# A change to a kernel

A Trainium2 kernel in raw Bass. Each change is traced through the code before it is run; then its result is given, and at the end why.

## The inputs

From the reference program:

~~~python
kernel_name = 'mk_adaln_ffn_d2_seqx_r2_0e5e32'
~~~

The reference program's inputs, by name, type and shape:

~~~text
x: float32 [32, 128, 1024]
itok_B_1_198: int32 [32]
itok_B_0_6: int32 [32]
L0_cond_weights: float32 [200, 128, 128]
L0_ffn_gate_w: float32 [64, 1024]
L0_ffn_wg: float32 [64, 1024, 384]
L0_ffn_wu: float32 [64, 1024, 384]
L0_ffn_wd: float32 [64, 384, 1024]
L1_cond_W: float32 [1024, 1024]
L1_cond_A: float32 [8, 16, 1024]
L1_cond_Bm: float32 [8, 1024, 16]
L1_cond_scalings: float32 [8]
L1_ffn_base_w: float32 [1024, 1024]
L1_ffn_base_b: float32 [1024]
L1_ffn_router_w: float32 [8, 1024]
L1_ffn_router_b: float32 [8]
L1_ffn_lora_A: float32 [8, 1024, 16]
L1_ffn_lora_B: float32 [8, 16, 1024]
~~~

## The kernel

This version passes the check below. Parts that the changes do not touch are left out, as marked.

~~~python
from contextlib import ExitStack
import concourse.bass as bass
from concourse import mybir
F32 = mybir.dt.float32
F32R = mybir.dt.float32r
BF16 = mybir.dt.bfloat16
I32 = mybir.dt.int32
ALU = mybir.AluOpType
ACT = mybir.ActivationFunctionType
AX_X = mybir.AxisListType.X
P = 128
NB = 32
D = 1024
E = 64
I = 384
CAP = 256
TOK = NB * P
NA = 8
R = 16
NX = D + NA + NA * R
CG = [(0, 384), (384, 768), (768, NX)]
UN = 1536
NRAW = 4
NHL = 8
NY = 4
NS = 3
FILL = 4
NB0 = 9
ZMIN = -87.8
class Count:
    def __init__(self, eng, sem):
        self.eng, self.sem, self.n = eng, sem, 0
    def mark(self, ins):
        self.n += 1
        ins.then_inc(self.sem, 1)
        return self.n
    def link(self, ins):
        self.eng.wait_ge(self.sem, self.mark(ins))
def adaln_ffn_kernel(nc, x, cond, adap, w0, gate_w, wg, wu, wd, W, A, Bm, scal,
# ... lines 40 to 43 left out
    yd = nc.dram_tensor("yd", (TOK + 2 * P, D), F32, kind="Internal").ap()
    yd4 = yd.rearrange("t (f s) -> (t f) s", f=4)
    wdr = nc.dram_tensor("wdr", (TOK + 2 * P, E), F32, kind="Internal").ap()
    acc = nc.dram_tensor("accd", (TOK + 2 * P, D), F32, kind="Internal").ap()
    tab = nc.dram_tensor("tabd", (E * NB + 1, P), F32, kind="Internal").ap()
    tab_v = tab[0:E * NB, :].rearrange("(e i) t -> i e t", i=NB)
    with ExitStack() as ctx:
        def sb(name, shape, dt, stack=None):
            return (stack or ctx).enter_context(nc.sbuf_tensor(name, shape, dt))
        def sem(name):
            return ctx.enter_context(nc.semaphore(name))
        ps = ctx.enter_context(nc.psum_tensor("ps", [P, 8, 512], F32))
        def bank(b, a=0, z=512, p=P):
            return ps[0:p, b, a:z]
        ident = sb("ident", [P, P], F32)
# ... lines 59 to 71 left out
        laR = sb("laR", [P, 8, NA, R], F32)
        bmR = sb("bmR", [P, 8, NA, R], F32)
# ... lines 74 to 88 left out
        G = sb("G", [P, 2, 2, P], F32, moe)
        Gj = sb("Gj", [P, 2, P], F32, moe)
        cnt = sb("cnt", [P, 2], F32, moe)
        HR = sb("HR", [P, NHL, UN], F32R, moe)
        LR = sb("LR", [P, NHL, UN], F32R, moe)
# ... lines 94 to 123 left out
        XR = sb("XR", [P, 2, 4, 8, 32], F32, moe)
        XH = sb("XH", [P, 2, 2, 8, P], F32R, moe)
        XL = sb("XL", [P, 2, 2, 8, P], F32R, moe)
        moe.close()
        x1 = sb("x1", [P, 6, D], F32)
        MH = sb("MH", [P, 9, NX], F32R)
        ML = sb("ML", [P, 9, NX], F32R)
        pre = ExitStack()
        WL = sb("WL", [P, 2, 8, P], F32R, pre)
        WH = sb("WH", [P, 2, 8, P], F32R, pre)
        BH = sb("BH", [P, 8, NX], F32R, pre)
        BL = sb("BL", [P, 8, NX], F32R, pre)
        pre.close()
        ar, lb = x1[:, 4, :], x1[:, 5, :]
        def wr(k):
            return x1[:, 2 + k % 2, :].rearrange("p (q d) -> p q d", q=8)
        xTH = sb("xTH", [P, 2, 8, 2 * P], F32R)
        xTL = sb("xTL", [P, 2, 8, 2 * P], F32R)
        ATH = sb("ATH", [P, 8, P], F32R)
        ATL = sb("ATL", [P, 8, P], F32R)
        lbH = sb("lbH", [P, D], F32R)
        lbL = sb("lbL", [P, D], F32R)
        bias = sb("bias", [P, D], F32)
        rb = sb("rb", [P, NA], F32)
        xaH = sb("xaH", [P, 2, 2 * P], F32R)
        xaL = sb("xaL", [P, 2, 2 * P], F32R)
        lg2 = sb("lg2", [P, NA], F32)
        mx2 = sb("mx2", [P, 1], F32)
        z2 = sb("z2", [P, 14], F32)
        t8 = sb("t8", [P, 8], F32)
        zr2 = sb("zr2", [P, 14], F32)
        e2 = sb("e2", [P, 2, NA], F32)
        g2 = sb("g2", [P, NA], F32)
        sm2 = sb("sm2", [P, 2], F32)
# ... lines 158 to 172 left out
        WG = [(b, b + 1) for b in range(4)] + [(b, b + 7) for b in range(4, NB, 7)]
# ... lines 174 to 188 left out
        d_bw = [sem(f"d_bw{i}") for i in range(5)]
        d_wr = [sem(f"d_wr{i}") for i in range(2)]
        s_bf, s_bh, s_bl, s_wh, s_wl = sem("s_bf"), sem("s_bh"), sem("s_bl"), sem("s_wh"), sem("s_wl")
        s_m, s_mh, s_ml = sem("s_m"), sem("s_mh"), sem("s_ml")
        d_ab, d_bi = sem("d_ab"), sem("d_bi")
        d_x1 = [sem(f"d_x1{i}") for i in range(6)]
        d_o = [sem(f"d_o{i}") for i in range(3)]
        s_at, s_ath, s_atl, s_lbh, s_lbl = sem("s_at"), sem("s_ath"), sem("s_atl"), sem("s_lbh"), sem("s_lbl")
        s_xf, s_xh, s_xl = sem("s_xf"), sem("s_xh"), sem("s_xl")
        s_xa, s_xah, s_xal = sem("s_xa"), sem("s_xah"), sem("s_xal")
        s_mm, s_z2, s_e2, s_mg, s_mt, s_mth, s_mtl = [sem(n) for n in ("s_mm", "s_z2", "s_e2", "s_mg", "s_mt", "s_mth", "s_mtl")]
        s_lo, s_fin, s_pb, s_pad = sem("s_lo"), sem("s_fin"), sem("s_pb"), sem("s_pad")
        units, pos = [], {}
        def stream(kinds, e):
            for k in kinds:
                pos[(k, e)] = len(units)
                units.append((k, e))
# ... lines 206 to 210 left out
        def unit_src(n):
            k, e = units[n]
            h = 0 if k[1] == "A" else UN
            if k[0] == "d":
                v = wd[e].rearrange("(p j) h -> p (j h)", j=3)
            else:
                v = (wg if k[0] == "g" else wu)[e].rearrange("(p k) i -> p (k i)", k=8)
            return v[:, h:h + UN]
        def wait_retired(eng, n):
            k, e = units[n]
            if k[0] == "d":
                eng.wait_ge(s_dn, 4 * (e + 1))
            else:
                eng.wait_ge(s_k, 2 * e + (1 if k[1] == "A" else 2))
        SB = [0, 1, 4, 5]
        TB = [3, 4, 5, 6]
        fq = {}
        for e in range(2):
            fq[("i", e)] = len(fq)
        for e in range(E):
            if e + 2 < E:
                fq[("i", e + 2)] = len(fq)
            for c in range(2):
                fq[("h", e, c)] = len(fq)
        def bcast(ap1, n):
            return ap1.rearrange("(a n) -> a n", a=1).to_broadcast([P, n])
        block = ctx.enter_context(nc.Block())
        @block.sync
        def _(eng):
# ... lines 240 to 245 left out
            def load_unit(n):
                if n >= NRAW:
                    eng.wait_ge(s_L, n - NRAW + 1)
                eng.dma_start(raw[:, n % NRAW, :], unit_src(n)).then_inc(d_raw[n % NRAW], 16)
            for i in range(NB + 1):
# ... lines 251 to 256 left out
                if i == 20:
                    eng.wait_ge(s_zr, 1)
                    for c in range(2):
                        r0 = TOK + c * P
                        for q in range(4):
                            eng.dma_start(yd[r0:r0 + P, q * 256:(q + 1) * 256], zrow[:, :]).then_inc(d_z, 16)
                            eng.dma_start(acc[r0:r0 + P, q * 256:(q + 1) * 256], zrow[:, 0:256]).then_inc(d_z, 16)
                        eng.dma_start(wdr[r0:r0 + P, :], zrow[:, 0:E]).then_inc(d_z, 16)
                    eng.dma_start(tab[E * NB:E * NB + 1, :], zrow[0:1, 0:P]).then_inc(d_z, 16)
                if i >= 1 and (i - 1) % 4 < NS:
                    j = i - 1
                    eng.wait_ge(d_x[j % 4], 16 * (j // 4 + 1))
                    eng.dma_start(acc[j * P:(j + 1) * P, :], xt[:, j % 4, :]).then_inc(d_as[j % 4], 16)
            rest = [i for i in range(NB) if i % 4 >= NS]
            def fill(n):
                i = rest[n]
                if n >= 2:
                    eng.wait_ge(d_ad[n % 2], 16 * (n // 2))
                eng.dma_start(acc[i * P:(i + 1) * P, :], x_r[i * P:(i + 1) * P, :]).then_inc(d_ad[n % 2], 16)
            for n in range(len(units)):
                if n < NRAW:
# ... lines 278 to 287 left out
                    with nc.allow_non_contiguous_dma(reason="64-byte rows"):
                        eng.dma_start(laR[:, :, e, :],
                                      lora_A[e].rearrange("(q p) r -> p q r", p=P)).then_inc(d_la, 16)
                        eng.dma_start(bmR[:, :, e, :],
                                      Bm[e].rearrange("(q p) r -> p q r", p=P)).then_inc(d_la, 16)
            def load_w(k):
                eng.dma_start(wr(k), W.rearrange("(q p) d -> p q d", p=P)[:, :, k * P:(k + 1) * P])\
                   .then_inc(d_wr[k % 2], 16)
            def load_b(j):
                if j >= 4:
                    eng.wait_ge(s_bf, 2 * j - 5)
                eng.dma_start(x1[:, SB[j % 4], :], base_w[j * P:(j + 1) * P, :]).then_inc(d_bw[j % 4], 16)
            eng.wait_ge(s_L, len(units) - 2)
            eng.dma_start(x1[0:NA, 2, :], router_w).then_inc(d_bw[4], 16)
            load_b(0)
            load_b(1)
# ... lines 304 to 311 left out
            eng.wait_ge(s_bf, 17)
            eng.dma_start(ar, A.rearrange("a r d -> (a r) d")).then_inc(d_ab, 16)
            eng.dma_start(lb, lora_B.rearrange("e r d -> (e r) d")).then_inc(d_ab, 16)
            for k in range(2, 8):
                eng.wait_ge(s_wl, k - 1)
                load_w(k)
            def load_x(t):
                eng.dma_start(x1[:, t % 6, :], acc[t * P:(t + 1) * P, :]).then_inc(d_x1[t % 6], 16)
            eng.wait_ge(d_sc, 32 * E)
            eng.wait_ge(s_bf, 17)
            load_x(0)
            load_x(1)
            eng.wait_ge(s_wl, 8)
            load_x(2)
            load_x(3)
            eng.wait_ge(s_m, 9)
            eng.dma_start(bias[:, :], bcast(base_b, D)).then_inc(d_bi, 16)
            eng.dma_start(rb[:, :], bcast(router_b, NA)).then_inc(d_bi, 16)
            eng.wait_ge(s_at, 2)
            eng.wait_ge(s_lbl, 1)
            for t in range(4, NB + 6):
                if t >= 6:
                    eng.wait_ge(s_fin, 2 * (t - 5))
                    eng.dma_start(out_r[(t - 6) * P:(t - 5) * P, :], osb[:, t % 3, :]).then_inc(d_o[t % 3], 16)
                if t < NB:
                    eng.dma_start(x1[:, t % 6, :], acc[t * P:(t + 1) * P, :]).then_inc(d_x1[t % 6], 16)
            for s in range(3):
                eng.wait_ge(d_o[s], 16 * len(range(s, NB, 3)))
        @block.gpsimd
        def _(eng):
            ch = Count(eng, s_pc)
            eng.memset(ident[:, :], 0.0)
            eng.memset(ones[:, :], 1.0)
# ... lines 345 to 366 left out
            def gather_tab(e):
                if e == 0:
                    for s in range(4):
                        eng.wait_ge(d_ts[s], 16 * (NB // 4))
                    eng.wait_ge(d_z, 16 * 19)
                    eng.wait_ge(s_idx, 1)
                if e >= 2:
                    eng.wait_ge(s_tok, 2 * (e - 1))
                for c in range(2):
                    eng.indirect_dma_start(G[:, e % 2, c, :], None, tab,
                                           bass.IndirectOffsetOnAxis(ap=rowi[:, c * E + e:c * E + e + 1], axis=0))\
                       .then_inc(d_g[e % 2], 16)
# ... lines 379 to 394 left out
            def gather_w(e):
                if e >= 2:
                    eng.wait_ge(s_wc, e - 1)
                else:
                    eng.wait_ge(d_wy, 16 * NB // 4)
                for c in range(2):
                    eng.indirect_dma_start(Wg[:, e % 2, c, :], None, wdr,
                                           bass.IndirectOffsetOnAxis(ap=toki[:, c * E + e:c * E + e + 1], axis=0))\
                       .then_inc(d_wg[e % 2], 16)
            def scatter(e):
                if e >= 1:
                    eng.wait_ge(d_sc, 32 * e)
                else:
                    for s in range(2):
                        eng.wait_ge(d_ad[s], 16 * ((4 - NS) * (NB // 4) // 2))
                for c in range(2):
                    eng.wait_ge(s_out, 4 * e + 2 * c + 2)
                    eng.indirect_dma_start(acc, bass.IndirectOffsetOnAxis(ap=toki[:, c * E + e:c * E + e + 1], axis=0),
                                           ot[:, c, :], None, compute_op=ALU.add).then_inc(d_sc, 16)
            gather_tab(0)
            gather_tab(1)
# ... lines 416 to 426 left out
                if e >= 1:
                    scatter(e - 1)
            eng.wait_ge(d_sc, 32 * E)
            eng.wait_ge(d_bi, 32)
            for t in range(NB):
                eng.wait_ge(d_x1[t % 6], 16 * (t // 6 + 1))
                eng.wait_ge(s_xf, 2 * (t + 1))
                eng.tensor_tensor(x1[:, t % 6, :], x1[:, t % 6, :], bias[:, :], ALU.add).then_inc(s_pb, 1)
        @block.tensor
        def _(eng):
            eng.wait_ge(s_cst, 1)
            eng.wait_ge(s_gwp, 1)
            for k in range(8):
                mm = eng.transpose(bank(4, k * E, (k + 1) * E), gwp[:, k * P:(k + 1) * P], ident[0:E, 0:E])
            mm.then_inc(s_gt, 1)
            def condition(i):
                g = wgroup[i]
                eng.wait_ge(d_w[g], 16 * (WG[g][1] - WG[g][0]))
                eng.wait_ge(d_x[i % 4], 16 * (i // 4 + 1))
                for h in range(2):
                    if i:
                        eng.wait_ge(s_yr, 2 * i - 1 + h)
                    eng.matmul(bank(h), wall[:, i % 16, :], xt[:, i % 4, h * 512:(h + 1) * 512],
                               start=True, stop=True).then_inc(s_Y, 1)
            def turn(i):
                eng.wait_ge(s_yr, 2 * i + 2)
                for f in range(2):
                    n = 2 * i + f
                    if n >= 2:
                        eng.wait_ge(s_yT, n - 1)
                    for q in range(4):
                        k = 4 * f + q
                        mm = eng.transpose(bank(2 + f, q * P, (q + 1) * P), yrow[:, i % NY, k * P:(k + 1) * P],
                                           ident[:, :])
                    mm.then_inc(s_T, 1)
            def logits(i):
                if i == 0:
                    eng.wait_ge(s_gte, 1)
                eng.wait_ge(s_yT, 2 * i + 2)
                if i >= 2:
                    eng.wait_ge(s_lgc, i - 1)
                for k in range(8):
                    mm = eng.matmul(bank(4 + i % 2, 0, E), yT[:, i % 2, k, :], gT[:, k, 0:E], start=(k == 0), stop=(k == 7))
                mm.then_inc(s_lg, 1)
            def counts(i):
                eng.wait_ge(s_mask, 2 * i + 2)
                if i >= 2:
                    eng.wait_ge(s_cte, i - 1)
                b = 6 + i % 2
                eng.matmul(bank(b, 0, P, E), mask[:, i % 4, :], tri[:, :], start=True, stop=(i == 0))
                if i:
                    eng.matmul(bank(b, 0, P, E), macc[:, (i - 1) % 4, :], ones[:, :], start=False, stop=True)
                eng.matmul(bank(b, P, P + E), ones[:, :], macc[:, i % 4, :], start=True, stop=True)\
                   .then_inc(s_cum, 1)
# ... lines 481 to 489 left out
            def repeat(e):
                q = fq[("i", e)]
                if q >= 2:
                    eng.wait_ge(s_fl, q - 1)
                else:
                    eng.wait_ge(s_cte, NB)
                eng.wait_ge(s_tok, 2 * e + 2)
                eng.matmul(bank(6 + q % 2, 0, 8), rep[:, :], tokq[:, e % 4, :], start=True, stop=True)\
                   .then_inc(s_f, 1)
            def turn_h(e, c):
                q = fq[("h", e, c)]
                eng.wait_ge(s_fl, q - 1)
                eng.wait_ge(s_hp, 2 * e + c + 1)
                for j in range(3):
                    mm = eng.transpose(bank(6 + q % 2, j * P, (j + 1) * P), prod[:, c, j, :], ident[:, :])
                mm.then_inc(s_f, 1)
# ... lines 506 to 547 left out
            def turn_b(n):
# ... lines 549 to 554 left out
                else:
# ... lines 556 to 559 left out
                    for r in range(4):
                        q = 4 * f + r
                        mm = eng.transpose(bank(n % 4, r * P, (r + 1) * P), x1[:, SB[j % 4], q * P:(q + 1) * P],
                                           ident[:, :])
                mm.then_inc(s_bf, 1)
            repeat(0)
            repeat(1)
# ... lines 567 to 578 left out
            for k in range(9):
                eng.wait_ge(s_wl, k + 1)
                if k >= 2:
                    eng.wait_ge(s_ml, k - 1)
                if k == 1:
                    eng.wait_ge(s_out, 4 * E)
                if k == 8:
                    eng.wait_ge(s_fl, len(fq))
                    eng.wait_ge(d_ab, 32)
                    for f in range(2):
                        for r in range(4):
                            q = 4 * f + r
                            mm = eng.transpose(bank(6 + f, r * P, (r + 1) * P), ar[:, q * P:(q + 1) * P], ident[:, :])
                        mm.then_inc(s_at, 1)
                b0 = 3 * (k % 2)
                for q in range(8):
                    for m, (X, Y) in enumerate([(WH, BH), (WH, BL), (WL, BH)]):
                        for g, (a, z) in enumerate(CG):
                            mm = eng.matmul(bank(b0 + g, 0, z - a), X[:, k % 2, q, :], Y[:, q, a:z],
                                            start=(q == 0 and m == 0), stop=(q == 7 and m == 2))
                mm.then_inc(s_m, 1)
            def turn_t(t, f):
                n = 2 * t + f
                if f == 0:
                    eng.wait_ge(d_x1[t % 6], 16 * (t // 6 + 1))
                if n == 3:
                    eng.wait_ge(s_atl, 1)
                elif n > 3:
                    eng.wait_ge(s_xl, n)
                else:
                    eng.wait_ge(s_ml, 8)
                for r in range(4):
                    k = 4 * f + r
                    mm = eng.transpose(bank(TB[min(n, 3)], r * P, (r + 1) * P), x1[:, t % 6, k * P:(k + 1) * P],
                                       ident[:, :])
                mm.then_inc(s_xf, 1)
            def adapter(g):
                eng.wait_ge(s_xl, 4 * (g + 1))
                if g:
                    eng.wait_ge(s_xal, 2 * g)
                    eng.wait_ge(s_mtl, 2 * g - 1)
                else:
                    eng.wait_ge(s_atl, 2)
                for k in range(8):
                    for m, (X, Y) in enumerate([(ATH, xTH), (ATH, xTL), (ATL, xTH)]):
                        mm = eng.matmul(bank(7, 0, 256), X[:, k, :], Y[:, g % 2, k, :],
                                        start=(k == 0 and m == 0), stop=(k == 7 and m == 2))
                mm.then_inc(s_xa, 1)
            def turn_m(t):
                eng.wait_ge(s_mg, t + 1)
                eng.wait_ge(s_xal, 2 * min((t + 1) // 2 + 1, NB // 2))
                if t:
                    eng.wait_ge(s_mtl, t)
                eng.transpose(bank(7, 256, 384), mg[:, :], ident[:, :]).then_inc(s_mt, 1)
            def lora(t):
                eng.wait_ge(s_mtl, t + 1)
                b0 = 3 * (t % 2)
                for m, (X, Y) in enumerate([(mgH, lbH), (mgH, lbL), (mgL, lbH)]):
                    for g, (a, z) in enumerate(CG):
                        z = min(z, D)
                        mm = eng.matmul(bank(b0 + g, 0, z - a), X[:, :], Y[:, a:z], start=False, stop=(m == 2),
                                        skip_group_check=True)
                mm.then_inc(s_lo, 1)
            for t in range(2):
                for f in range(2):
                    turn_t(t, f)
            adapter(0)
            for t in range(NB):
                g, o = t // 2, (t % 2) * P
                if t >= 2:
                    eng.wait_ge(s_fin, 2 * (t - 1))
                else:
                    eng.wait_ge(s_ml, 9)
                if t == 0:
                    eng.wait_ge(s_lbl, 1)
                b0 = 3 * (t % 2)
                for k in range(9):
# ... lines 656 to 661 left out
                    for m, (X, Y) in enumerate(ops):
                        for n, (a, z) in enumerate(CG):
                            mm = eng.matmul(bank(b0 + n, 0, z - a), X, Y[:, k, a:z],
                                            start=(k == 0 and m == 0), stop=(k == 8 and m == 2))
                    if k == 8:
                        mm.then_inc(s_mm, 1)
                    if k in (2, 5) and t + 2 < NB:
                        turn_t(t + 2, (k - 2) // 3)
                    if k == 3 and t:
                        turn_m(t - 1)
                    if k == 6 and t:
                        lora(t - 1)
                if t % 2 and t + 1 < NB:
                    adapter(g + 1)
# ... lines 676 to 678 left out
        def _(eng):
            def evac_y(i):
                if i >= NY:
                    eng.wait_ge(d_ys[i % NY], 16 * (i // NY))
                    eng.wait_ge(s_T, 2 * (i - NY) + 2)
                for h in range(2):
                    eng.wait_ge(s_Y, 2 * i + h + 1)
                    eng.activation(yrow[:, i % NY, :].rearrange("q (f j a) -> q f a j", f=4, j=8)[:, 2 * h:2 * h + 2],
                                   bank(h).rearrange("q (f a j) -> q f a j", f=2, j=8), ACT.Copy).then_inc(s_yr, 1)
            def store_y(i):
                eng.wait_ge(s_yr, 2 * i + 2)
                eng.dma_start(yd[i * P:(i + 1) * P, :], yrow[:, i % NY, :]).then_inc(d_ys[i % NY], 16)
            def copy_l(i):
                eng.wait_ge(s_lg, i + 1)
                if i >= 4:
                    eng.wait_ge(s_z, i - 3)
                eng.activation(lgs[:, i % 4, :], bank(4 + i % 2, 0, E), ACT.Copy).then_inc(s_lgc, 1)
            def exps(i):
                eng.wait_ge(s_z, i + 1)
                eng.activation(eb[:, i % 4, :], zz[:, i % 4, :], ACT.Exp).then_inc(s_e, 1)
            def copy_c(i):
                eng.wait_ge(s_cum, i + 1)
                if i >= 4:
                    eng.wait_ge(d_ts[i % 4], 16 * (i // 4))
                    eng.wait_ge(s_cb, i - 3)
                eng.activation(ct[:, i % 4, :], bank(6 + i % 2, 0, P, E), ACT.Copy)
                eng.activation(cb[:, i % 4, :], bank(6 + i % 2, P, P + E), ACT.Copy).then_inc(s_cte, 1)
            def store_c(i):
                eng.wait_ge(s_cte, i + 1)
                eng.dma_start(tab_v[i], ct[:, i % 4, :]).then_inc(d_ts[i % 4], 16)
            def store_w(i):
                eng.wait_ge(s_wy, i + 1)
                a = i - 3
                eng.dma_start(wdr[a * P:(i + 1) * P, :].rearrange("(b q) e -> q b e", q=P),
                              wy[:, a:i + 1, :]).then_inc(d_wy, 16)
# ... lines 714 to 728 left out
            def split(k, e):
                n = pos[(k, e)]
                eng.wait_ge(d_raw[n % NRAW], 16 * (n // NRAW + 1))
                if n >= NHL:
                    wait_retired(eng, n - NHL)
                eng.activation(HR[:, (n + 2) % NHL, :], raw[:, n % NRAW, :], ACT.Copy).then_inc(s_H, 1)
            def high_x(e, c):
                eng.wait_ge(s_vt, 2 * e + c + 1)
                eng.activation(XH[:, e % 2, c, :, :].rearrange("p j (q t) -> p q j t", q=4), XR[:, c, :, :, :],
                               ACT.Copy).then_inc(s_vh, 1)
            def high_h(e, c):
                q = fq[("h", e, c)]
                eng.wait_ge(s_f, q + 1)
                eng.activation(hH[:, c, :, :], bank(6 + q % 2, 0, I), ACT.Copy).then_inc(s_fh, 1)
            def silu(e, c):
                eng.wait_ge(s_k, 2 * e + 2)
                if e:
                    eng.wait_ge(s_hp, 2 * (e - 1) + c + 1)
                eng.activation(sil[:, c, :], bank(2 * c, 0, I), ACT.Silu).then_inc(s_sl, 1)
            def result(e, c, h):
                if e:
                    eng.wait_ge(d_sc, 32 * e)
                eng.wait_ge(s_wc, e + 1)
                eng.wait_ge(s_dn, 4 * e + 2 * c + h + 1)
                eng.activation(ot[:, c, h * 512:(h + 1) * 512], bank(4 + h), ACT.Copy,
                               scale=wcol[:, c * E + e:c * E + e + 1]).then_inc(s_out, 1)
# ... lines 755 to 758 left out
            def high_b(n):
                eng.wait_ge(s_bf, n + 1)
                if n == 0:
                    eng.activation(BH[:, :, D:D + NA], bank(0, 0, 64).rearrange("p (q a) -> p q a", q=8), ACT.Copy)\
                       .then_inc(s_bh, 1)
                else:
                    j, f = divmod(n - 1, 2)
                    eng.activation(BH[:, 4 * f:4 * f + 4, j * P:(j + 1) * P],
                                   bank(n % 4).rearrange("p (q n) -> p q n", q=4), ACT.Copy).then_inc(s_bh, 1)
# ... lines 768 to 796 left out
                    result(e - 1, 1, 1)
            for n in range(NB0, 17):
                high_b(n)
            eng.wait_ge(s_dn, 4 * E)
            def high_w(k):
                if k < 8:
                    eng.wait_ge(d_wr[k % 2], 16 * (k // 2 + 1))
                    src = wr(k)
                else:
                    src = bmR[:, :, :, :].rearrange("p q a r -> p q (a r)")
                if k >= 2:
                    eng.wait_ge(s_m, k - 1)
                eng.activation(WH[:, k % 2, :, :], src, ACT.Copy).then_inc(s_wh, 1)
            def high_m(k):
                eng.wait_ge(s_m, k + 1)
                b0 = 3 * (k % 2)
                eng.activation(MH[:, k, 0:768].rearrange("p (g n) -> p g n", g=2), ps[:, b0:b0 + 2, 0:384], ACT.Copy)
                eng.activation(MH[:, k, 768:NX], bank(b0 + 2, 0, NX - 768), ACT.Copy).then_inc(s_mh, 1)
            high_w(0)
            high_w(1)
            eng.wait_ge(d_sc, 32 * E)
            for k in range(9):
                high_m(k)
                if k + 2 < 9:
                    high_w(k + 2)
            eng.wait_ge(d_ab, 32)
            for f in range(2):
                eng.wait_ge(s_at, f + 1)
                eng.activation(ATH[:, 4 * f:4 * f + 4, :], bank(6 + f), ACT.Copy).then_inc(s_ath, 1)
            def high_t(t, f):
                eng.wait_ge(s_xf, 2 * t + f + 1)
                g, o = t // 2, (t % 2) * P
                eng.activation(xTH[:, g % 2, 4 * f:4 * f + 4, o:o + P],
                               bank(TB[min(2 * t + f, 3)]).rearrange("p (k n) -> p k n", k=4),
                               ACT.Copy).then_inc(s_xh, 1)
            def high_a(g):
                eng.wait_ge(s_xa, g + 1)
                for o in range(2):
                    b = 2 * g + o
                    eng.activation(xaH[:, g % 2, o * P:(o + 1) * P], bank(7, o * P, (o + 1) * P), ACT.Copy,
                                   scale=mk[:, b:b + 1]).then_inc(s_xah, 1)
            def exp2(t):
                eng.wait_ge(s_z2, t + 1)
                if t >= 2:
                    eng.wait_ge(s_mg, t - 1)
                eng.activation(e2[:, t % 2, :], z2[:, 0:NA], ACT.Exp).then_inc(s_e2, 1)
            def high_g(t):
                eng.wait_ge(s_mt, t + 1)
                if t:
                    eng.wait_ge(s_lo, t)
                eng.activation(mgH[:, :], bank(7, 256, 384), ACT.Copy).then_inc(s_mth, 1)
            for t in range(2):
                for f in range(2):
                    high_t(t, f)
            eng.activation(lbH[:, :], lb, ACT.Copy).then_inc(s_lbh, 1)
            high_a(0)
            for t in range(NB):
                if t:
                    exp2(t - 1)
                if t + 2 < NB:
                    high_t(t + 2, 0)
                if t:
                    high_g(t - 1)
                if t + 2 < NB:
                    high_t(t + 2, 1)
                if t % 2 and t + 1 < NB:
                    high_a(t // 2 + 1)
            exp2(NB - 1)
            high_g(NB - 1)
        @block.vector
        def _(eng):
# ... lines 868 to 880 left out
            for f in range(4):
                mm = eng.tensor_copy(gwp.rearrange("e (f j a) -> e f j a", f=4, j=8)[:, f],
                                     gw.rearrange("e (f a j) -> e f j a", f=4, j=8)[:, f])
            mm.then_inc(s_gwp, 1)
            eng.wait_ge(s_gt, 1)
            eng.tensor_copy(gT[:, :, 0:E], bank(4).rearrange("p (k e) -> p k e", k=8)).then_inc(s_gte, 1)
# ... lines 887 to 890 left out
            def evac_t(i, f):
                eng.wait_ge(s_T, 2 * i + f + 1)
                if i >= 2:
                    eng.wait_ge(s_lg, i - 1)
                eng.tensor_copy(yT[:, i % 2, 4 * f:4 * f + 4, :], bank(2 + f)).then_inc(s_yT, 1)
            seen = {}
            def top(i):
                eng.wait_ge(s_lgc, i + 1)
                seen["m", i] = ch.mark(eng.max(m8[:, i % 4, :], lgs[:, i % 4, :]))
            def shift(i):
                eng.wait_ge(s_dv, seen["m", i])
                b = i % 4
                eng.tensor_scalar(z8[:, b, :], m8[:, b, :], m8[:, b, 0:1], ZMIN, ALU.subtract, ALU.max)
                eng.tensor_scalar(zz[:, b, :], lgs[:, b, :], m8[:, b, 0:1], ZMIN, ALU.subtract, ALU.max)\
                   .then_inc(s_z, 1)
            def choose(i):
                eng.wait_ge(s_z, i + 1)
                b = i % 4
                seen["r", i] = ch.mark(eng.match_replace(zr[:, b, :], z8[:, b, :], zz[:, b, :], 1.0))
            def marks(i):
                eng.wait_ge(s_dv, seen["r", i])
                b = i % 4
                if i >= 4:
                    eng.wait_ge(s_cum, i - 2)
                eng.tensor_scalar(mask[:, b, :], zr[:, b, :], 0.5, None, ALU.is_ge).then_inc(s_mask, 1)
                if i:
                    eng.wait_ge(s_mask, 2 * i)
                    eng.scalar_tensor_tensor(macc[:, b, :], zr[:, b, :], 0.5, macc[:, (i - 1) % 4, :],
                                             ALU.is_ge, ALU.add).then_inc(s_mask, 1)
                else:
                    eng.tensor_scalar(macc[:, 0, :], zr[:, 0, :], 0.5, None, ALU.is_ge).then_inc(s_mask, 1)
            def weigh(i):
                b = i % 4
                eng.wait_ge(s_e, i + 1)
                seen["w", i] = ch.mark(eng.scalar_tensor_tensor(
                    wm[:, b, :], zr[:, b, :], 0.5, eb[:, b, :], ALU.is_ge, ALU.mult, accum_out=sm[:, b:b + 1]))
            def invert(i):
                eng.wait_ge(s_dv, seen["w", i])
                b = i % 4
                seen["c", i] = ch.mark(eng.reciprocal(rc[:, b:b + 1], sm[:, b:b + 1]))
            def share(i):
                eng.wait_ge(s_dv, seen["c", i])
                b = i % 4
                eng.tensor_scalar(wy[:, i, :], wm[:, b, :], rc[:, b:b + 1], None, ALU.mult).then_inc(s_wy, 1)
            def tiles(i):
                eng.wait_ge(s_cte, i + 1)
                if i:
                    eng.wait_ge(s_cb, i)
                eng.scalar_tensor_tensor(tacc[:, 0, :], cb[:, i % 4, :], slot[:, 0:1], tacc[:, 0, :],
                                         ALU.is_le, ALU.add)
                eng.scalar_tensor_tensor(tacc[:, 1, :], cb[:, i % 4, :], slot[:, 1:2], tacc[:, 1, :],
                                         ALU.is_le, ALU.add).then_inc(s_cb, 1)
# ... lines 943 to 969 left out
            def split(k, e):
                n = pos[(k, e)]
                eng.wait_ge(s_H, n + 1)
                eng.tensor_tensor(LR[:, (n + 2) % NHL, :], raw[:, n % NRAW, :], HR[:, (n + 2) % NHL, :].bitcast(F32),
                                  ALU.subtract).then_inc(s_L, 1)
            def turn_x(e, c):
                eng.wait_ge(d_xg[c], 64 * (e + 1))
                if e:
                    eng.wait_ge(s_vl, 2 * (e - 1) + c + 1)
                eng.transpose(XR[:, c, :, :, :].rearrange("p q j t -> p (q j t)"),
                              Xg[:, c, :, :].rearrange("p q s -> p (q s)")).then_inc(s_vt, 1)
            def low_x(e, c):
                eng.wait_ge(s_vh, 2 * e + c + 1)
                eng.tensor_tensor(XL[:, e % 2, c, :, :].rearrange("p j (q t) -> p q j t", q=4), XR[:, c, :, :, :],
                                  XH[:, e % 2, c, :, :].rearrange("p j (q t) -> p q j t", q=4).bitcast(F32),
                                  ALU.subtract).then_inc(s_vl, 1)
            def index(e):
                q = fq[("i", e)]
                eng.wait_ge(s_f, q + 1)
                eng.tensor_scalar(idx4[:, e % 4, :], bank(6 + q % 2, 0, 8), 4.0, f4[:, 0:1], ALU.mult, ALU.add)\
                   .then_inc(s_i4, 1)
                eng.wait_ge(s_i4, e + 1)
                eng.engine_nop().then_inc(s_fl, 1)
            def low_h(e, c):
                q = fq[("h", e, c)]
                eng.wait_ge(s_fh, 2 * e + c + 1)
                eng.tensor_tensor(hL[:, c, :, :].rearrange("p k n -> p (k n)"), bank(6 + q % 2, 0, I),
                                  hH[:, c, :, :].rearrange("p k n -> p (k n)").bitcast(F32),
                                  ALU.subtract).then_inc(s_fl, 1)
            def product(e, c):
                eng.wait_ge(s_sl, 2 * e + c + 1)
                if e:
                    eng.wait_ge(s_f, fq[("h", e - 1, c)] + 1)
                eng.tensor_tensor(prod[:, c, :, :].rearrange("q j p -> q p j"),
                                  sil[:, c, :].rearrange("q (p j) -> q p j", j=3),
                                  bank(2 * c + 1, 0, I).rearrange("q (p j) -> q p j", j=3),
                                  ALU.mult).then_inc(s_hp, 1)
# ... lines 1007 to 1021 left out
            def column(e):
                eng.wait_ge(d_wg[e % 2], 32 * (e // 2 + 1))
                eng.tensor_copy(wcol[:, :].rearrange("p (c e) -> p c e", c=2)[:, :, e], Wg[:, e % 2, :, e])\
                   .then_inc(s_wc, 1)
# ... lines 1026 to 1067 left out
            eng.tensor_tensor(BL[:, :, D + NA:NX], laR[:, :, :, :].rearrange("p q a r -> p q (a r)"),
                              BH[:, :, D + NA:NX].bitcast(F32), ALU.subtract).then_inc(s_bl, 1)
            for n in range(17):
                eng.wait_ge(s_bh, n + 2)
# ... lines 1072 to 1080 left out
            def low_w(k):
                eng.wait_ge(s_wh, k + 1)
                src = wr(k) if k < 8 else bmR[:, :, :, :].rearrange("p q a r -> p q (a r)")
                eng.tensor_tensor(WL[:, k % 2, :, :], src, WH[:, k % 2, :, :].bitcast(F32), ALU.subtract)\
                   .then_inc(s_wl, 1)
            def low_m(k):
                eng.wait_ge(s_mh, k + 1)
                b0 = 3 * (k % 2)
                eng.tensor_tensor(ML[:, k, 0:768].rearrange("p (g n) -> p g n", g=2), ps[:, b0:b0 + 2, 0:384],
                                  MH[:, k, 0:768].rearrange("p (g n) -> p g n", g=2).bitcast(F32), ALU.subtract)
                eng.tensor_tensor(ML[:, k, 768:NX], bank(b0 + 2, 0, NX - 768), MH[:, k, 768:NX].bitcast(F32),
                                  ALU.subtract).then_inc(s_ml, 1)
            eng.wait_ge(s_dn, 4 * E)
            low_w(0)
            low_w(1)
            for k in range(9):
                low_m(k)
                if k + 2 < 9:
                    low_w(k + 2)
            eng.memset(z2[:, 8:14], 1e30).then_inc(s_pad, 1)
            for f in range(2):
                eng.wait_ge(s_ath, f + 1)
                eng.tensor_tensor(ATL[:, 4 * f:4 * f + 4, :].rearrange("p k n -> p (k n)"), bank(6 + f),
                                  ATH[:, 4 * f:4 * f + 4, :].rearrange("p k n -> p (k n)").bitcast(F32),
                                  ALU.subtract).then_inc(s_atl, 1)
            def low_t(t, f):
                eng.wait_ge(s_xh, 2 * t + f + 1)
                g, o = t // 2, (t % 2) * P
                a = (slice(None), g % 2, slice(4 * f, 4 * f + 4), slice(o, o + P))
                eng.tensor_tensor(xTL[a], bank(TB[min(2 * t + f, 3)]).rearrange("p (k n) -> p k n", k=4),
                                  xTH[a].bitcast(F32), ALU.subtract).then_inc(s_xl, 1)
            def low_a(g):
                for o in range(2):
                    b = 2 * g + o
                    eng.wait_ge(s_xah, 2 * g + 2)
                    a = (slice(None), g % 2, slice(o * P, (o + 1) * P))
                    eng.scalar_tensor_tensor(xaL[a], bank(7, o * P, (o + 1) * P), mk[:, b:b + 1], xaH[a].bitcast(F32),
                                             ALU.mult, ALU.subtract).then_inc(s_xal, 1)
            def gate_of(t):
                b2 = 3 * (t % 2) + 2
                eng.wait_ge(s_mm, t + 1)
                if t == 0:
                    eng.wait_ge(d_bi, 32)
                    eng.wait_ge(s_pad, 1)
                ch.link(eng.tensor_tensor(lg2[:, :], bank(b2, 256, 264), rb[:, :], ALU.add))
                ch.link(eng.tensor_reduce(mx2[:, :], lg2[:, :], AX_X, ALU.max))
                if t:
                    eng.wait_ge(s_e2, t)
                ch.link(eng.tensor_scalar(z2[:, 0:NA], lg2[:, :], mx2[:, 0:1], ZMIN, ALU.subtract, ALU.max))
                eng.engine_nop().then_inc(s_z2, 1)
                ch.link(eng.max(t8[:, :], z2[:, :]))
                ch.link(eng.match_replace(zr2[:, :], t8[:, :], z2[:, :], 1.0))
                eng.wait_ge(s_e2, t + 1)
                ch.link(eng.scalar_tensor_tensor(g2[:, :], zr2[:, 0:NA], 0.5, e2[:, t % 2, :], ALU.is_ge, ALU.mult,
                                                 accum_out=sm2[:, 0:1]))
                ch.link(eng.reciprocal(sm2[:, 1:2], sm2[:, 0:1]))
                ch.link(eng.tensor_scalar(gate[:, :], g2[:, :], sm2[:, 1:2], 2.0, ALU.mult, ALU.mult))
                if t:
                    eng.wait_ge(s_mt, t)
                eng.tensor_tensor(mg[:, :].rearrange("p (a r) -> p a r", a=NA),
                                  bank(b2, 264, 392).rearrange("p (a r) -> p a r", a=NA),
                                  gate[:, :].unsqueeze(2).to_broadcast([P, NA, R]), ALU.mult).then_inc(s_mg, 1)
            def low_g(t):
                eng.wait_ge(s_mth, t + 1)
                eng.tensor_tensor(mgL[:, :], bank(7, 256, 384), mgH[:, :].bitcast(F32), ALU.subtract)\
                   .then_inc(s_mtl, 1)
            def final(t):
                b0, s = 3 * (t % 2), t % 6
                eng.wait_ge(s_lo, t + 1)
                eng.wait_ge(s_pb, t + 1)
                if t >= 3:
                    eng.wait_ge(d_o[t % 3], 16 * (t // 3))
                eng.tensor_tensor(osb[:, t % 3, 0:768].rearrange("p (g n) -> p g n", g=2), ps[:, b0:b0 + 2, 0:384],
                                  x1[:, s, 0:768].rearrange("p (g n) -> p g n", g=2), ALU.add).then_inc(s_fin, 1)
                eng.tensor_tensor(osb[:, t % 3, 768:D], bank(b0 + 2, 0, 256), x1[:, s, 768:D],
                                  ALU.add).then_inc(s_fin, 1)
            for t in range(2):
                for f in range(2):
                    low_t(t, f)
            eng.wait_ge(s_lbh, 1)
            eng.tensor_tensor(lbL[:, :], lb, lbH[:, :].bitcast(F32), ALU.subtract).then_inc(s_lbl, 1)
            low_a(0)
            for t in range(NB):
                if t:
                    gate_of(t - 1)
                if t + 2 < NB:
                    low_t(t + 2, 0)
                if t:
                    low_g(t - 1)
                if t + 2 < NB:
                    low_t(t + 2, 1)
                if t:
                    final(t - 1)
                if t % 2 and t + 1 < NB:
                    low_a(t // 2 + 1)
            gate_of(NB - 1)
            low_g(NB - 1)
            final(NB - 1)
_INS = ["x", "itok_B_1_198", "itok_B_0_6", "L0_cond_weights", "L0_ffn_gate_w", "L0_ffn_wg", "L0_ffn_wu", "L0_ffn_wd",
        "L1_cond_W", "L1_cond_A", "L1_cond_Bm", "L1_cond_scalings", "L1_ffn_base_w", "L1_ffn_base_b",
        "L1_ffn_router_w", "L1_ffn_router_b", "L1_ffn_lora_A", "L1_ffn_lora_B"]
def kernel(**inputs):
# ... lines 1183 to 1188 left out
    for name in _INS:
        a = _np.ascontiguousarray(inputs[name])
        arrays[f"in_{name}"] = a
        args.append(nc.dram_tensor(f"in_{name}", a.shape, _mybir.dt.from_np(a.dtype), kind="ExternalInput").ap())
    o = nc.dram_tensor("out_0", (32, 128, 1024), _mybir.dt.float32, kind="ExternalOutput").ap()
# ... lines 1194 to 1197 left out
~~~

## The check

Each version is built for the chip and then run in the instruction-level simulator with its race detector on. The run must end, and the outputs must be finite and agree with the reference within bounds. A version can fail by a data race, a semaphore race, a deadlock, NaN or inf, wrong values, a read of memory that it has not written, or a refusal by the build. The simulator fills memory that was never written with NaN and refuses most reads of bytes that still belong to an earlier tile. The race detector takes semaphore waits and drains, with what follows from them, as order. Queue order serves between TensorE's matmuls and transposes, except in the row-tile case below; on another engine it does not order a compute instruction's write after an earlier compute instruction's read, whatever the distance. It also counts as data races, when nothing orders them, two engines on one PSUM bank and 32-partition quadrant, reads included; two matmuls from different row tiles of one tiling mode into one bank and quadrant; and two Pool instructions in which different Q7 cores both read or both write the same 16 partitions, the cores being counted from each operand's start partition. A wait on an engine's compute instruction covers its earlier compute instructions. Most reads of SBUF or PSUM bytes last written under another tensor's name are refused, padding included.

## Change 1, to the kernel above

~~~diff
--- before.py
+++ after.py
@@ -134,7 +134,9 @@
         BH = sb("BH", [P, 8, NX], F32R, pre)
         BL = sb("BL", [P, 8, NX], F32R, pre)
         pre.close()
-        ar, lb = x1[:, 4, :], x1[:, 5, :]
+        ar, lb, arp = x1[:, 4, :], x1[:, 5, :], x1[:, 3, :]
+        def xq(t):
+            return (bmR if t % 2 else laR)[:, :, :, :].rearrange("p q a r -> p (q a r)")
         def wr(k):
             return x1[:, 2 + k % 2, :].rearrange("p (q d) -> p q d", q=8)
         xTH = sb("xTH", [P, 2, 8, 2 * P], F32R)
@@ -148,6 +150,7 @@
         xaH = sb("xaH", [P, 2, 2 * P], F32R)
         xaL = sb("xaL", [P, 2, 2 * P], F32R)
         lg2 = sb("lg2", [P, NA], F32)
+        xr = sb("xr", [P, 2, 4, 8, 32], F32)
         mx2 = sb("mx2", [P, 1], F32)
         z2 = sb("z2", [P, 14], F32)
         t8 = sb("t8", [P, 8], F32)
@@ -192,9 +195,11 @@
         s_m, s_mh, s_ml = sem("s_m"), sem("s_mh"), sem("s_ml")
         d_ab, d_bi = sem("d_ab"), sem("d_bi")
         d_x1 = [sem(f"d_x1{i}") for i in range(6)]
+        d_xq = [sem(f"d_xq{i}") for i in range(2)]
+        s_xr, s_arp = sem("s_xr"), sem("s_arp")
         d_o = [sem(f"d_o{i}") for i in range(3)]
         s_at, s_ath, s_atl, s_lbh, s_lbl = sem("s_at"), sem("s_ath"), sem("s_atl"), sem("s_lbh"), sem("s_lbl")
-        s_xf, s_xh, s_xl = sem("s_xf"), sem("s_xh"), sem("s_xl")
+        s_xh, s_xl = sem("s_xh"), sem("s_xl")
         s_xa, s_xah, s_xal = sem("s_xa"), sem("s_xah"), sem("s_xal")
         s_mm, s_z2, s_e2, s_mg, s_mt, s_mth, s_mtl = [sem(n) for n in ("s_mm", "s_z2", "s_e2", "s_mg", "s_mt", "s_mth", "s_mtl")]
         s_lo, s_fin, s_pb, s_pad = sem("s_lo"), sem("s_fin"), sem("s_pb"), sem("s_pad")
@@ -223,7 +228,6 @@
             else:
                 eng.wait_ge(s_k, 2 * e + (1 if k[1] == "A" else 2))
         SB = [0, 1, 4, 5]
-        TB = [3, 4, 5, 6]
         fq = {}
         for e in range(2):
             fq[("i", e)] = len(fq)
@@ -291,8 +295,11 @@
                         eng.dma_start(bmR[:, :, e, :],
                                       Bm[e].rearrange("(q p) r -> p q r", p=P)).then_inc(d_la, 16)
             def load_w(k):
-                eng.dma_start(wr(k), W.rearrange("(q p) d -> p q d", p=P)[:, :, k * P:(k + 1) * P])\
-                   .then_inc(d_wr[k % 2], 16)
+                with nc.allow_non_contiguous_dma(reason="128-byte runs"):
+                    for f in range(4):
+                        c = f * 256 + 32 * k
+                        eng.dma_start(wr(k)[:, :, 32 * f:32 * f + 32],
+                                      W.rearrange("(q p) d -> p q d", p=P)[:, :, c:c + 32]).then_inc(d_wr[k % 2], 16)
             def load_b(j):
                 if j >= 4:
                     eng.wait_ge(s_bf, 2 * j - 5)
@@ -323,11 +330,24 @@
             load_x(1)
             eng.wait_ge(s_wl, 8)
             load_x(2)
-            load_x(3)
+            def load_q(t):
+                if t >= 2:
+                    eng.wait_ge(s_xr, t - 1)
+                for f in range(4):
+                    eng.dma_start(xq(t)[32 * f:32 * f + 32, :].rearrange("s (q c) -> s q c", q=4),
+                                  acc[t * P:(t + 1) * P, f * 256:(f + 1) * 256].rearrange("(q s) c -> s q c", q=4))\
+                       .then_inc(d_xq[t % 2], 16)
+            load_q(0)
+            eng.wait_ge(s_wl, 9)
+            load_q(1)
             eng.wait_ge(s_m, 9)
             eng.dma_start(bias[:, :], bcast(base_b, D)).then_inc(d_bi, 16)
             eng.dma_start(rb[:, :], bcast(router_b, NA)).then_inc(d_bi, 16)
             eng.wait_ge(s_at, 2)
+            load_x(3)
+            load_q(2)
+            load_q(3)
+            load_q(4)
             eng.wait_ge(s_lbl, 1)
             for t in range(4, NB + 6):
                 if t >= 6:
@@ -335,6 +355,8 @@
                     eng.dma_start(out_r[(t - 6) * P:(t - 5) * P, :], osb[:, t % 3, :]).then_inc(d_o[t % 3], 16)
                 if t < NB:
                     eng.dma_start(x1[:, t % 6, :], acc[t * P:(t + 1) * P, :]).then_inc(d_x1[t % 6], 16)
+                if 6 <= t < NB + 1:
+                    load_q(t - 1)
             for s in range(3):
                 eng.wait_ge(d_o[s], 16 * len(range(s, NB, 3)))
         @block.gpsimd
@@ -430,7 +452,6 @@
             eng.wait_ge(d_bi, 32)
             for t in range(NB):
                 eng.wait_ge(d_x1[t % 6], 16 * (t // 6 + 1))
-                eng.wait_ge(s_xf, 2 * (t + 1))
                 eng.tensor_tensor(x1[:, t % 6, :], x1[:, t % 6, :], bias[:, :], ALU.add).then_inc(s_pb, 1)
         @block.tensor
         def _(eng):
@@ -584,11 +605,11 @@
                     eng.wait_ge(s_out, 4 * E)
                 if k == 8:
                     eng.wait_ge(s_fl, len(fq))
-                    eng.wait_ge(d_ab, 32)
+                    eng.wait_ge(s_arp, 1)
                     for f in range(2):
                         for r in range(4):
                             q = 4 * f + r
-                            mm = eng.transpose(bank(6 + f, r * P, (r + 1) * P), ar[:, q * P:(q + 1) * P], ident[:, :])
+                            mm = eng.transpose(bank(6 + f, r * P, (r + 1) * P), arp[:, q * P:(q + 1) * P], ident[:, :])
                         mm.then_inc(s_at, 1)
                 b0 = 3 * (k % 2)
                 for q in range(8):
@@ -597,21 +618,6 @@
                             mm = eng.matmul(bank(b0 + g, 0, z - a), X[:, k % 2, q, :], Y[:, q, a:z],
                                             start=(q == 0 and m == 0), stop=(q == 7 and m == 2))
                 mm.then_inc(s_m, 1)
-            def turn_t(t, f):
-                n = 2 * t + f
-                if f == 0:
-                    eng.wait_ge(d_x1[t % 6], 16 * (t // 6 + 1))
-                if n == 3:
-                    eng.wait_ge(s_atl, 1)
-                elif n > 3:
-                    eng.wait_ge(s_xl, n)
-                else:
-                    eng.wait_ge(s_ml, 8)
-                for r in range(4):
-                    k = 4 * f + r
-                    mm = eng.transpose(bank(TB[min(n, 3)], r * P, (r + 1) * P), x1[:, t % 6, k * P:(k + 1) * P],
-                                       ident[:, :])
-                mm.then_inc(s_xf, 1)
             def adapter(g):
                 eng.wait_ge(s_xl, 4 * (g + 1))
                 if g:
@@ -639,9 +645,6 @@
                         mm = eng.matmul(bank(b0 + g, 0, z - a), X[:, :], Y[:, a:z], start=False, stop=(m == 2),
                                         skip_group_check=True)
                 mm.then_inc(s_lo, 1)
-            for t in range(2):
-                for f in range(2):
-                    turn_t(t, f)
             adapter(0)
             for t in range(NB):
                 g, o = t // 2, (t % 2) * P
@@ -665,8 +668,6 @@
                                             start=(k == 0 and m == 0), stop=(k == 8 and m == 2))
                     if k == 8:
                         mm.then_inc(s_mm, 1)
-                    if k in (2, 5) and t + 2 < NB:
-                        turn_t(t + 2, (k - 2) // 3)
                     if k == 3 and t:
                         turn_m(t - 1)
                     if k == 6 and t:
@@ -800,7 +801,7 @@
             eng.wait_ge(s_dn, 4 * E)
             def high_w(k):
                 if k < 8:
-                    eng.wait_ge(d_wr[k % 2], 16 * (k // 2 + 1))
+                    eng.wait_ge(d_wr[k % 2], 64 * (k // 2 + 1))
                     src = wr(k)
                 else:
                     src = bmR[:, :, :, :].rearrange("p q a r -> p q (a r)")
@@ -823,12 +824,13 @@
             for f in range(2):
                 eng.wait_ge(s_at, f + 1)
                 eng.activation(ATH[:, 4 * f:4 * f + 4, :], bank(6 + f), ACT.Copy).then_inc(s_ath, 1)
-            def high_t(t, f):
-                eng.wait_ge(s_xf, 2 * t + f + 1)
+            def high_r(t):
                 g, o = t // 2, (t % 2) * P
-                eng.activation(xTH[:, g % 2, 4 * f:4 * f + 4, o:o + P],
-                               bank(TB[min(2 * t + f, 3)]).rearrange("p (k n) -> p k n", k=4),
-                               ACT.Copy).then_inc(s_xh, 1)
+                eng.wait_ge(s_xr, t + 1)
+                if t >= 4:
+                    eng.wait_ge(s_mm, t - 3)
+                eng.activation(xTH[:, g % 2, :, o:o + P].rearrange("p j (q t) -> p q j t", q=4), xr[:, t % 2, :, :, :],
+                               ACT.Copy).then_inc(s_xh, 2)
             def high_a(g):
                 eng.wait_ge(s_xa, g + 1)
                 for o in range(2):
@@ -845,20 +847,18 @@
                 if t:
                     eng.wait_ge(s_lo, t)
                 eng.activation(mgH[:, :], bank(7, 256, 384), ACT.Copy).then_inc(s_mth, 1)
-            for t in range(2):
-                for f in range(2):
-                    high_t(t, f)
+            eng.wait_ge(d_ab, 32)
+            high_r(0)
+            high_r(1)
             eng.activation(lbH[:, :], lb, ACT.Copy).then_inc(s_lbh, 1)
             high_a(0)
             for t in range(NB):
                 if t:
                     exp2(t - 1)
                 if t + 2 < NB:
-                    high_t(t + 2, 0)
+                    high_r(t + 2)
                 if t:
                     high_g(t - 1)
-                if t + 2 < NB:
-                    high_t(t + 2, 1)
                 if t % 2 and t + 1 < NB:
                     high_a(t // 2 + 1)
             exp2(NB - 1)
@@ -1097,18 +1097,32 @@
                 low_m(k)
                 if k + 2 < 9:
                     low_w(k + 2)
+                if k == 6:
+                    eng.wait_ge(d_ab, 32)
+                    eng.wait_ge(s_wl, 8)
+                    for f in range(4):
+                        mm = eng.tensor_copy(arp.rearrange("p (j f i) -> p f j i", f=4, j=8)[:, f],
+                                             ar.rearrange("p (f j i) -> p f j i", f=4, j=8)[:, f])
+                    mm.then_inc(s_arp, 1)
             eng.memset(z2[:, 8:14], 1e30).then_inc(s_pad, 1)
             for f in range(2):
                 eng.wait_ge(s_ath, f + 1)
                 eng.tensor_tensor(ATL[:, 4 * f:4 * f + 4, :].rearrange("p k n -> p (k n)"), bank(6 + f),
                                   ATH[:, 4 * f:4 * f + 4, :].rearrange("p k n -> p (k n)").bitcast(F32),
                                   ALU.subtract).then_inc(s_atl, 1)
-            def low_t(t, f):
-                eng.wait_ge(s_xh, 2 * t + f + 1)
+            def turn_r(t):
+                eng.wait_ge(d_xq[t % 2], 64 * (t // 2 + 1))
+                eng.transpose(xr[:, t % 2, :, :, :].rearrange("p q j t -> p (q j t)"),
+                              xq(t)).then_inc(s_xr, 1)
+            def low_r(t):
                 g, o = t // 2, (t % 2) * P
-                a = (slice(None), g % 2, slice(4 * f, 4 * f + 4), slice(o, o + P))
-                eng.tensor_tensor(xTL[a], bank(TB[min(2 * t + f, 3)]).rearrange("p (k n) -> p k n", k=4),
-                                  xTH[a].bitcast(F32), ALU.subtract).then_inc(s_xl, 1)
+                eng.wait_ge(s_xh, 2 * t + 2)
+                a = (slice(None), g % 2, slice(None), slice(o, o + P))
+                if t >= 4:
+                    eng.wait_ge(s_mm, t - 3)
+                eng.tensor_tensor(xTL[a].rearrange("p j (q t) -> p q j t", q=4), xr[:, t % 2, :, :, :],
+                                  xTH[a].rearrange("p j (q t) -> p q j t", q=4).bitcast(F32),
+                                  ALU.subtract).then_inc(s_xl, 2)
             def low_a(g):
                 for o in range(2):
                     b = 2 * g + o
@@ -1154,23 +1168,25 @@
                                   x1[:, s, 0:768].rearrange("p (g n) -> p g n", g=2), ALU.add).then_inc(s_fin, 1)
                 eng.tensor_tensor(osb[:, t % 3, 768:D], bank(b0 + 2, 0, 256), x1[:, s, 768:D],
                                   ALU.add).then_inc(s_fin, 1)
-            for t in range(2):
-                for f in range(2):
-                    low_t(t, f)
+            turn_r(0)
+            turn_r(1)
+            low_r(0)
+            low_r(1)
             eng.wait_ge(s_lbh, 1)
             eng.tensor_tensor(lbL[:, :], lb, lbH[:, :].bitcast(F32), ALU.subtract).then_inc(s_lbl, 1)
             low_a(0)
+            turn_r(2)
             for t in range(NB):
                 if t:
                     gate_of(t - 1)
-                if t + 2 < NB:
-                    low_t(t + 2, 0)
                 if t:
                     low_g(t - 1)
                 if t + 2 < NB:
-                    low_t(t + 2, 1)
+                    low_r(t + 2)
                 if t:
                     final(t - 1)
+                if t + 3 < NB:
+                    turn_r(t + 3)
                 if t % 2 and t + 1 < NB:
                     low_a(t // 2 + 1)
             gate_of(NB - 1)
~~~

### Trace

1. Hunks, in order.
- Names: `arp` is x1 slot 3; `xq(t)` is laR (even t) or bmR (odd t) viewed as [128, 1024].
- New SBUF `xr` [P, 2, 4, 8, 32] F32, 8192 B per partition, after `lg2`.
- Semaphores `d_xq` (2), `s_xr`, `s_arp` arrive; `s_xf` and `TB` go.
- sync: `load_w` becomes four DMAs; `load_q` is added; `load_x(3)` moves behind `s_at`.
- gpsimd: the `s_xf` wait goes.
- tensor: `s_arp` replaces `d_ab`, transposes read `arp`; `turn_t` and its calls go.
- scalar: the `d_wr` count becomes 64 per load; `high_r` replaces `high_t`.
- vector: copy ar to arp after k == 6; `turn_r` and `low_r` replace `low_t`; loop order changes.

2. Does the new layout still contract matching indices? `load_q` puts x[32q+s, 256f+c] at partition 32f+s, column 256q+c. A transpose of 32×32 blocks, with c = 32j+i, gives xr[32f+i, q, j, s] = x[32q+s, 256f+32j+i]. `high_r` writes xTH[32f+i, j, 32q+s]. So chunk j, partition 32f+i holds feature 256f+32j+i.
`load_w` puts W column 256f+32k+i at wr column 32f+i; as stationary operand that becomes row 32f+i of MH[:, k], the same feature. `arp` column 128j+32f+i is ar column 256f+32j+i, so ATH[32f+i, j] also matches. Chunk k = 8 comes from bmR and pairs with xa, which is not permuted. Values agree.

3. Are the operands legal? `turn_r` is an F32 [128, 1024] Vector transpose in SBUF; the Trainium skill says that transpose works on 32×32 blocks, which step 2 relies on. `high_r` and `low_r` use three free dims, SBUF only. `load_q` keeps partitions in dim 0: 32 × 4 × 256 on both sides. `load_w` ends at c+32 = 768+224+32 = 1024, in bounds, with 128-byte runs under the allowance.
`then_inc(s_xh, 2)` and `then_inc(s_xl, 2)` are a compute increment above 1. The overview of the Trainium skill states that compute semaphores increment by 1. No printed line shows the builder refusing 2, so a small doubt remains here.

4. Where does `xr` lie, and who owned those bytes? From the base of the closed `pre` stack: xTH and xTL 32768, ATH to bias 20480 (53248), rb 32 (53280), xaH and xaL 4096 (57376), lg2 32 (57408). So xr is 57408..65600. `pre` holds WL and WH to 16384, BH to 53504, BL to 90624: xr lies in BL. BL's last readers are the k = 8 matmuls. `turn_r(0)` follows `low_m(8)`, which waits `s_mh` 9, which follows `s_m` 9. Closed. The names shifted by 8 KiB are first written after that point too: the z2 memset follows `low_m(8)`, the others come later still.
xTH over WL/WH: `high_r(0)` waits `s_xr` 1, hence also after `s_m` 9.

5. laR and bmR reused: do old readers finish? `load_q(0)` follows `eng.wait_ge(s_wl, 8)`; that covers the earlier Vector subtraction reading laR, and through `s_wh` 8 earlier Scalar work. `load_q(1)` follows `s_wl` 9: `low_w(8)` has read bmR, and `high_w(8)` is covered by `s_wh` 9. Both tensors are opened on ctx, not on `moe`, and keep their names. acc is complete since sync waited `d_sc` 32E.

6. arp in slot 3. Last users are `wr(7)`'s readers. Vector waits `s_wl` 8 itself, and `low_w(7)` waited `s_wh` 8. `d_ab` 32 covers ar. Only the fourth copy increments `s_arp`, which covers the earlier three. PE at k = 8 waits `s_arp`; `load_x(3)` waits `s_at` 2. Slot 4 is reloaded after `s_at` 2 as well, so the copy's read of ar is done; slot 5 after `s_lbl`.
Cycle? The copy needs `low_m(6)` and `low_w(8)`, thus `s_m` 7; PE blocks only at k = 8. None.

7. DMA counts. `load_w`: 4 × 16 = 64, two slots; load k waits `s_wl` k-1, so load k-2 was fully consumed. `load_q(t)` waits `s_xr` t-1, meaning `turn_r(t-2)` finished, so `d_xq[t%2]` was already at 64·(t//2). The wait of 64·(t//2+1) needs all four new DMAs. No mixed increments.

8. xr slots on Vector: does `turn_r` overwrite after its own unordered read? Queue order alone does not serve.
- `turn_r(2)` after `low_r(0)`: `low_r(0)` and `low_r(1)` raise `s_xl` to 4, `adapter(0)` waits 4, then `s_xa`, `high_a(0)`, `s_xah` 2, and `low_a(0)` waits it. Ordered. `turn_r(3)` after `low_r(1)` likewise.
- Middle: at t = 10 `turn_r(13)` writes slot 1, last read by `low_r(11)` at t = 9. `gate_of(9)` stands between and its `ch.link` waits on later Vector instructions, covering it.
- `turn_r(4)` at t = 1: `gate_of(0)` covers `low_r(2)`.
Scalar's reads are covered because `low_r` waits `s_xh`.

9. xTH/xTL reuse. `high_r(4)` waits `s_mm` 1: tile 0 and the earlier `adapter(0)` are done with that half. Generally tile t-4 is finished. `low_r` has the same wait. Vector's own read of xTH in `low_r(t-4)` precedes: that `s_mm` followed the adapter's `s_xl` wait. `adapter(g)` needs 4(g+1), which two tiles of 2 each supply, and precedes the matmuls of its tiles.

10. Deadlock in the pipeline? Sync stops at `load_q(4)` for `s_xr` 3, `turn_r(2)`; that needs `load_q(2)` (issued after `s_xr` 1) and `low_a(0)`, which needs nothing later from sync. Scalar at t needs `turn_r(t+2)`, at the end of Vector's iteration t-1; its `final(t-2)` needs `lora(t-2)` in PE tile t-1, fed by `low_g(t-2)` before it. `load_q(5)` at sync t = 6 needs `s_fin` 2, `final(0)` in iteration 1; `turn_r(5)` comes in iteration 2. The last, `load_q(31)` at sync t = 32, needs `s_fin` 54, `final(26)` in iteration 27; `turn_r(31)` is in iteration 28. No cycle.

11. Removed waits. No engine transposes the x tiles in x1 any longer, so gpsimd may add bias once `d_x1` arrives; `final` waits `s_pb`, and reload waits `s_fin`. Banks 3 to 6 lose the x transposes; tiles 0 and 1 wait `s_ml` 9, later ones `s_fin`. Bank 7 keeps the `s_atl`, `s_xal` and `s_mtl` waits. Lines 656 to 661 are left out; if they name only operands and the xa wait, as the rest suggests, nothing there depends on `s_xf`.

12. Weighing: no fault follows from the printed lines. The riskiest new access is `turn_r` overwriting an xr slot behind Vector's own `low_r`; the `ch.link` waits in `gate_of`, and `low_a(0)`'s `s_xah` wait at the start, close it. The increment of 2 leaves a little doubt for the build. The forecast is a pass.

Verdict before the run: it passes the check (chance of passing: 82 in 100).

### Result

The version passed the check.

## Why change 1 passed

A near version deadlocked:

~~~text
DeadlockException: Deadlock detected!
simulate(): machine quiescent with 54 timeline(s) still parked — deadlock:
  core 0 I-1101: parked on SemWait { wait: SyncWait { sync_type: semaphore, id: 230, ant_name: Some("s_fin"), wait_mode: sem_ge_imm, wait_value: Some(2), wait_reg: None }, receive_overhead_ns: 0 }
  core 0 I-16713: parked on SemWait { wait: SyncWait { sync_type: semaphore, id: 230, ant_name: Some("s_fin"), wait_mode: sem_ge_imm, wait_value: Some(2), wait_reg: None }, receive_overhead_ns: 29 }
~~~

From that version to this one:

~~~diff
--- before.py
+++ after.py
@@ -200,5 +200,5 @@
         d_o = [sem(f"d_o{i}") for i in range(3)]
         s_at, s_ath, s_atl, s_lbh, s_lbl = sem("s_at"), sem("s_ath"), sem("s_atl"), sem("s_lbh"), sem("s_lbl")
-        s_xf, s_xh, s_xl = sem("s_xf"), sem("s_xh"), sem("s_xl")
+        s_xh, s_xl = sem("s_xh"), sem("s_xl")
         s_xa, s_xah, s_xal = sem("s_xa"), sem("s_xah"), sem("s_xal")
         s_mm, s_z2, s_e2, s_mg, s_mt, s_mth, s_mtl = [sem(n) for n in ("s_mm", "s_z2", "s_e2", "s_mg", "s_mt", "s_mth", "s_mtl")]
@@ -348,4 +348,5 @@
             load_q(2)
             load_q(3)
+            load_q(4)
             eng.wait_ge(s_lbl, 1)
             for t in range(4, NB + 6):
@@ -355,6 +356,6 @@
                 if t < NB:
                     eng.dma_start(x1[:, t % 6, :], acc[t * P:(t + 1) * P, :]).then_inc(d_x1[t % 6], 16)
-                if 6 <= t < NB + 2:
-                    load_q(t - 2)
+                if 6 <= t < NB + 1:
+                    load_q(t - 1)
             for s in range(3):
                 eng.wait_ge(d_o[s], 16 * len(range(s, NB, 3)))
@@ -1183,8 +1184,8 @@
                 if t + 2 < NB:
                     low_r(t + 2)
+                if t:
+                    final(t - 1)
                 if t + 3 < NB:
                     turn_r(t + 3)
-                if t:
-                    final(t - 1)
                 if t % 2 and t + 1 < NB:
                     low_a(t // 2 + 1)
~~~

The tightest place is the loop closed by sync and Vector. Inside the sync loop `load_q` sits behind `eng.wait_ge(s_fin, 2 * (t - 5))`, while `final`, which raises `s_fin`, shares Vector's queue with `turn_r`, which waits for that load.

Here `load_q(4)` is issued before the loop. At sync t = 6, `load_q(t - 1)` issues load 5 after `s_fin` 2, which `final(0)` supplies in Vector iteration 1; `turn_r(5)` needs it only in iteration 2. In general `load_q(u)` needs `final(u - 5)` from iteration u-4, and `turn_r(u)` runs in iteration u-3.

The near version put `load_q(4)` at t = 6 behind `s_fin` 2. In Vector iteration 1 `turn_r(4)`, needing `d_xq[0]` at 192, stood before `final(0)`, which gives that `s_fin` 2. Neither could move. Both printed waits are on `s_fin` 2: likely sync at t = 6, and TensorE's `eng.wait_ge(s_fin, 2 * (t - 1))` at tile 2.

By the code, the earlier load and `final` before `turn_r` each break the cycle alone (neither alone was run). The rule comes from the code: a wait must not depend on an instruction queued behind it on the same engine.

The trace in hindsight. The forecast was right. Step 10 decided it: it set `load_q(5)` against `final(0)` in iteration 1 and `turn_r(5)` in iteration 2, and the last trip against `s_fin` 54, `final(26)` and iteration 28. Those counts agree with the code. Step 12 named the reuse of `xr` as the riskiest access; the near run broke on load order, which step 10 had closed. Step 3's doubt is settled for builder and simulator: `then_inc(s_xh, 2)` and `then_inc(s_xl, 2)` were accepted. For the chip it stays open beside the skill page's compute increment of 1. Step 11 rested partly on a guess about left-out lines 656 to 661.

To carry over. When prefetch DMAs join a loop whose issuing queue waits on a later stage's semaphore, compare, for the first loop-issued load and in general, the iteration that raises that semaphore with the one that consumes the load, including their order within one engine's iteration.
